# A change to a kernel

A Trainium2 kernel in raw Bass. Each change is traced through the code before it is run; then its result is given, and at the end why.

## The inputs

From the reference program:

~~~python
kernel_name = 'mk_adj_preln_d4_adj_r2_b262f6'
~~~

The reference program's inputs, by name, type and shape:

~~~text
x: float32 [128, 128, 128]
adj: float32 [128, 128]
L0_gnn_W1: float32 [256, 128]
L0_gnn_b1: float32 [256]
L0_gnn_g1: float32 [256]
L0_gnn_be1: float32 [256]
L0_gnn_W2: float32 [128, 256]
L0_gnn_b2: float32 [128]
L0_gnn_g2: float32 [128]
L0_gnn_be2: float32 [128]
L1_gnn_W_lin: float32 [128, 128]
L1_gnn_W_val: float32 [128, 128]
L1_gnn_a: float32 [4, 32]
L1_gnn_W_out: float32 [128, 128]
L1_gnn_src: int32 [256]
L1_gnn_dst: int32 [256]
L2_gnn_W1: float32 [128, 128]
L2_gnn_b1: float32 [128]
L2_gnn_W2: float32 [128, 128]
L2_gnn_b2: float32 [128]
L3_gnn_Wg0: float32 [128, 128]
L3_gnn_bg0: float32 [128]
L3_gnn_Wg1: float32 [128, 128]
L3_gnn_bg1: float32 [128]
L3_gnn_Wih: float32 [4, 512, 128]
L3_gnn_Whh: float32 [4, 512, 128]
L3_gnn_bih: float32 [4, 512]
L3_gnn_bhh: float32 [4, 512]
~~~

## The kernel

This version passes the check below. Parts that the changes do not touch are left out, as marked.

~~~python
from contextlib import ExitStack
import concourse.bass as bass
from concourse import mybir
F32 = mybir.dt.float32
F32R = mybir.dt.float32r
I32 = mybir.dt.int32
ALU = mybir.AluOpType
ACT = mybir.ActivationFunctionType
AX = mybir.AxisListType
P = 128
HID = 256
E = 256
# ... lines 13 to 25 left out
TINY = 1e-30
# ... lines 27 to 38 left out
        self.eng, self.sem, self.n, self.loop = eng, sem, 0, None
    def mark(self, ins):
        ins.then_inc(self.sem, 1)
        self.n += 1
    def sync(self, back=0):
        n = self.n - back
        self.eng.wait_ge(self.sem, n if self.loop is None else self.loop[0] * self.loop[1] + n)
# ... lines 46 to 48 left out
    def enter(self, turn, per, start=0):
# ... lines 50 to 55 left out
def at(turn, lane, lanes=LANES):
    return turn * lanes + lane + 1
def mark(k, lane):
    return k * PAIR + lane + 1
def piped(eng, stages, steps, run, link=None, per=0):
# ... lines 61 to 78 left out
def constants(nc, T, sem):
    iotas = sem("iotas")
    ident, SUB, LT = T["IAQ"][:, 0:P], T["SUB"], T["LT"]
    with nc.Block() as block:
        @block.gpsimd
        def _(pool):
# ... lines 85 to 88 left out
            nc.gpsimd.memset(T["ones"][:, :], 1.0)
            nc.gpsimd.memset(T["tiny"][:, :], TINY)
# ... lines 91 to 99 left out
            nc.gpsimd.affine_select(out=LT[:, :], in_=LT[:, :], compare_op=ALU.is_gt, fill=0.0, base=0,
# ... lines 101 to 116 left out
def root_refined(nc, link, y, a, r):
    link(nc.vector.reciprocal(r, y))
# ... lines 119 to 121 left out
def graph_matrices(nc, T, sb, pb, sem):
# ... lines 123 to 129 left out
    with nc.Block() as block:
        @block.vector
        def _(v):
# ... lines 133 to 139 left out
            link.mark(nc.vector.tensor_scalar(pos[:, :], s[:, 3:4], 0.0, None, ALU.is_gt))
            link.mark(nc.vector.tensor_scalar(deg[:, 0:1], s[:, 3:4], 1.0, None, ALU.add))
            nc.vector.tensor_scalar(deg[:, 1:2], s[:, 3:4], TINY, None, ALU.max).then_inc(deg_ready, 1)
            v.wait_ge(root, 1)
            root_refined(nc, link, di[:, :], deg[:, :], dr[:, :])
            link(nc.vector.reciprocal(di[:, :], di[:, :]))
# ... lines 146 to 158 left out
        def _(a):
            a.wait_ge(deg_ready, 1)
            nc.scalar.activation(di[:, :], deg[:, :], ACT.Sqrt).then_inc(root, 1)
        @block.tensor
        def _(p):
            nc.tensor.matmul(pa[0:1, 0:P], T["ones"][:, 0:1], adjT[:, :], start=True, stop=True).then_inc(sums, 1)
# ... lines 165 to 184 left out
                link(nc.vector.tensor_scalar(less[:, t, :], keyr[:, :], keyc[:, t:t + 1], None, ALU.is_lt))
            link(nc.vector.tensor_reduce(rank[:, :], less[:, :, :], AX.X, ALU.add))
            for t in range(ET):
                link.mark(nc.vector.tensor_scalar(perm[:, t, :], T["erow"][:, :], rank[:, t:t + 1], None, ALU.is_equal))
            link.sync()
            v.sem_inc(perm_ready, 1)
            v.wait_ge(sorted_rows, 1)
            link.mark(nc.vector.tensor_copy(SR[:, :], pr[:, 0, :]))
            link(nc.vector.tensor_copy(DR[:, :], pr[:, 1, :]))
            v.wait_ge(sorted_cols, 1)
            link(nc.vector.tensor_copy(SC[:, :, :], pc[:, 0:2 * ET]))
            link.mark(nc.vector.tensor_scalar(T["DT"][:, :], DR[:, :], T["jcol"][:, :], None, ALU.is_equal))
            nc.vector.tensor_scalar(srcT[:, :], SR[:, :], T["jcol"][:, :], None, ALU.is_equal).then_inc(src_hot, 1)
            v.wait_ge(src_hot, 1)
            link(nc.vector.tensor_tensor(T["GT"][:, :], srcT[:, :], T["DT"][:, :], ALU.add))
            for t in range(ET):
                link.mark(nc.vector.tensor_scalar(T["S"][:, t, :], T["erow"][:, 0:P], SC[:, t, 0:1], None, ALU.is_equal))
                link(nc.vector.tensor_scalar(hot[:, t, :], T["erow"][:, 0:P], SC[:, t, 1:2], None, ALU.is_equal))
            v.wait_ge(rows_picked, 1)
            link(nc.vector.tensor_tensor(picked[:, :, :], hot[:, :, :], pv[:, 0:ET * P].rearrange("p (t m) -> p t m", t=ET), ALU.mult))
            link(nc.vector.tensor_reduce(val[:, :], picked[:, :, :], AX.X, ALU.add))
            nc.vector.tensor_scalar(val[:, :], val[:, :], EPS_LOG, None, ALU.add).then_inc(val_ready, 1)
            link(nc.vector.tensor_tensor(same[:, 0:E - 1], SR[:, 0:E - 1], SR[:, 1:E], ALU.is_equal))
            link.mark(nc.vector.memset(T["keep"][:, 0, 0:1], 0.0))
            link.mark(nc.vector.memset(T["keep"][:, 1, E - 1:E], 0.0))
            link.mark(nc.vector.tensor_copy(T["keep"][:, 0, 1:E], same[:, 0:E - 1]))
            link(nc.vector.tensor_copy(T["keep"][:, 1, 0:E - 1], same[:, 0:E - 1]))
            link(nc.vector.tensor_scalar(T["far"][:, :, :], T["keep"][:, :, :], -1.0, FAR, ALU.add, ALU.mult))
            v.wait_ge(log_rows, 1)
            link.mark(nc.vector.tensor_copy(T["logw"][:, :], pl[:, 0:E]))
        @block.scalar
        def _(a):
            a.wait_ge(val_ready, 1)
            nc.scalar.activation(lv[:, :], val[:, :], ACT.Ln).then_inc(log_ready, 1)
        @block.tensor
        def _(p):
            p.wait_ge(perm_ready, 1)
            for w in range(2):
                for t in range(ET):
                    last = nc.tensor.matmul(pr[:, w, :], T["sdcol"][:, t, w:w + 1].broadcast_to([P, P]), perm[:, t, :],
                                            start=(t == 0), stop=(t == ET - 1))
            last.then_inc(sorted_rows, 1)
            for r in range(ET):
                for t in range(ET):
                    last = nc.tensor.matmul(pc[:, 2 * r:2 * r + 2], perm[:, t, r * P:(r + 1) * P], T["sdcol"][:, t, :],
                                            start=(t == 0), stop=(t == ET - 1))
            last.then_inc(sorted_cols, 1)
            p.wait_ge(src_hot, 1)
            for r in range(ET):
                last = nc.tensor.matmul(pv[:, r * P:(r + 1) * P], srcT[:, r * P:(r + 1) * P], T["adj"][:, :], start=True, stop=True)
            last.then_inc(rows_picked, 1)
            p.wait_ge(log_ready, 1)
            for r in range(ET):
                last = nc.tensor.matmul(pl[:, r * P:(r + 1) * P], lv[:, r:r + 1].broadcast_to([P, P]), ident, start=True, stop=True)
            last.then_inc(log_rows, 1)
def norm_tiles(sb, tag):
    return dict(st=sb(f"ln_st{tag}", [P, PAIR * GB, 6]), **{k: sb(f"ln_{k}{tag}", [P, PAIR * GB]) for k in ("s", "m", "q", "sd", "r", "b")})
def norm_statistics(nc, link, N, x, k):
    st = N["st"]
    for l in range(PAIR):
        for b in range(GB):
            link.mark(nc.vector.bn_stats(st[:, l * GB + b, :], x[:, bass.ds(of_pair(k, l) + b * P, P)]))
    link.sync()
    link.mark(nc.vector.tensor_tensor(N["s"][:, :], st[:, :, 1], st[:, :, 4], ALU.add))
    link.mark(nc.vector.tensor_tensor(N["sd"][:, :], st[:, :, 2], st[:, :, 5], ALU.add))
    link(nc.vector.tensor_tensor(N["m"][:, :], st[:, :, 1], st[:, :, 4], ALU.subtract))
    link(nc.vector.scalar_tensor_tensor(N["m"][:, :], N["m"][:, :], P / 4.0, N["m"][:, :], ALU.mult, ALU.mult))
    link(nc.vector.tensor_tensor(N["q"][:, :], N["sd"][:, :], N["m"][:, :], ALU.add))
    return nc.vector.tensor_scalar(N["q"][:, :], N["q"][:, :], 1.0 / P, EPS, ALU.mult, ALU.add)
NORM_STATISTICS = PAIR * GB + 5
NORM_SCALE = 5
def eigenvectors(nc, sb, pb, sem, T):
    IAQ, LT, ones, jcol, points, SUB = T["IAQ"], T["LT"], T["ones"], T["jcol"], T["points"], T["SUB"]
    ident, A, Qt = IAQ[:, 0:P], IAQ[:, P:2 * P], IAQ[:, 2 * P:3 * P]
    U, UT, tiny = T["U"], T["UT"], T["tiny"]
    hotrow = sb("hotrow", [P, 2 * P])
    xm = sb("xm", [P, 1]); c3 = sb("c3", [P, 3]); sgn = sb("sgn", [P, 1]); two = sb("two", [P, 1]); s2t = sb("s2t", [P, 1])
    beta = sb("beta", [P, 1]); mu = sb("mu", [P, 1]); rmu = sb("rmu", [P, 1]); mu0 = sb("mu0", [P, 1]); u = sb("u", [P, 1])
    nh = sb("nh", [P, 2]); nhinv = sb("nhinv", [P, 1]); utcol = sb("utcol", [P, 1])
    urow = sb("urow", [P, P])
# ... lines 265 to 271 stand in the diff
    REFLECTORS = P - 2
    HT = 6
    assert REFLECTORS % HT == 0
    PER = 20
    def nth(turn, r):
        return turn * HT + r
    with nc.Block() as block:
        @block.vector
        def _(v):
            link = Link(v, step)
            link.mark(nc.vector.memset(hotrow[:, :], 0.0))
            link.sync()
            link(nc.vector.memset(hotrow[:, P - 1:P], 1.0))
            v.sem_inc(q_ready, 1)
            v.sem_inc(a_ready, 1)
            def column_sums(r):
                nc.vector.scalar_tensor_tensor(c3[:, :], masks[:, r % 2, :], acol[:, 0:1], acol[:, :], ALU.mult, ALU.mult).then_inc(cols_ready, 1)
                nc.vector.tensor_tensor(xm[:, :], acol[:, 0:1], masks[:, r % 2, 0:1], ALU.mult).then_inc(xm_ready, 1)
            link.mark(nc.vector.memset(acol[:, 1:2], 1.0))
            link(nc.vector.tensor_copy(acol[:, 0:3:2], A[:, 0:1].broadcast_to([P, 2])))
            v.wait_ge(masks_ready, 1)
            column_sums(0)
            with v.Fori(0, REFLECTORS // HT) as turn:
                link.enter(turn, PER * HT)
# ... lines 296 to 311 stand in the diff
                    link.mark(nc.vector.tensor_tensor(u1[:, :], beta[:, :], nalpha[:, :], ALU.add))
                    link.sync(1)
                    link.mark(nc.vector.reciprocal(nh[:, 1:2], nh[:, 0:1]))
                    v.wait_ge(xrow_ready, nth(turn, r) + 1)
                    link.mark(nc.vector.scalar_tensor_tensor(urow[:, :], hotrow[:, bass.ds(turn * -HT + (P - 2 - r), P)], beta[:, :], pX[:, 0:P],
                                                             ALU.mult, ALU.subtract))
                    link.sync(1)
                    link(nc.vector.tensor_tensor(nhinv[:, :], nh[:, 1:2], two[:, :], ALU.mult))
                    v.wait_ge(u_ready, nth(turn, r) + 1)
                    link(nc.vector.tensor_tensor(utcol[:, :], u[:, :], nhinv[:, :], ALU.mult))
                    link.mark(nc.vector.tensor_tensor(ut2[:, :], utcol[:, :], nhinv[:, :], ALU.mult))
                    v.wait_ge(masks_ready, nth(turn, r) + 2)
                    v.wait_ge(prow_ready, nth(turn, r) + 1)
                    link.mark(nc.vector.tensor_tensor_reduce(out=junk[:, :], in0=pP[:, 0:P], in1=urow[:, :], scale=1.0,
                                                             scalar=0.0, op0=ALU.mult, op1=ALU.add, accum_out=dot[:, :]))
                    link.mark(nc.vector.scalar_tensor_tensor(a1[:, :], pP[:, nxt], utcol[:, :], A[:, nxt], ALU.mult, ALU.add))
                    v.wait_ge(pcol_ready, nth(turn, r) + 1)
                    link.mark(nc.vector.tensor_tensor(p2[:, :], pC[:, 0:1], nhinv[:, :], ALU.mult))
                    link.sync()
                    link(nc.vector.scalar_tensor_tensor(wcol[:, :], ut2[:, :], dot[:, :], p2[:, :], ALU.mult, ALU.add))
                    link(nc.vector.scalar_tensor_tensor(acol[:, 0:3:2], wcol[:, 0:1].broadcast_to([P, 2]), u1[:, :], a1[:, 0:1].broadcast_to([P, 2]),
                                                        ALU.mult, ALU.add))
                    column_sums(r + 1)
                    link(nc.vector.scalar_tensor_tensor(A1[:, :], pP[:, 0:P], utcol[:, :], A, ALU.mult, ALU.add))
                    nc.vector.scalar_tensor_tensor(A, urow[:, :], wcol[:, :], A1[:, :], ALU.mult, ALU.add).then_inc(a_ready, 1)
                    v.wait_ge(qrow_ready, nth(turn, r) + 1)
                    nc.vector.scalar_tensor_tensor(Qt, pQ[:, 0:P], utcol[:, :], Qt, ALU.mult, ALU.add).then_inc(q_ready, 1)
                link.leave(REFLECTORS // HT)
        @block.gpsimd
        def _(pool):
            def write(k, r):
                nc.gpsimd.tensor_copy(masks[:, r % 2, 0:3:2], LT[:, bass.ds(k, 2)]).then_inc(mask_step, 1)
                nc.gpsimd.tensor_copy(masks[:, r % 2, 1:2], ident[:, bass.ds(k + 1, 1)]).then_inc(mask_step, 1)
            write(0, 0)
            pool.wait_ge(mask_step, 2)
            pool.sem_inc(masks_ready, 1)
            with pool.Fori(0, REFLECTORS // HT) as turn:
                for r in range(HT):
                    pool.wait_ge(xm_ready, nth(turn, r) + 1)
                    pool.sem_inc(T["passed_p"], 1)
                    write(turn * HT + (r + 1), r + 1)
                    pool.wait_ge(mask_step, nth(turn, r) * 2 + 4)
                    pool.sem_inc(masks_ready, 1)
        @block.scalar
        def _(a):
# ... lines 357 to 370 stand in the diff
                    t.wait_ge(u_ready, nth(turn, r) + 1)
                    t.wait_ge(a_ready, nth(turn, r) + 1)
                    nc.tensor.matmul(pP[:, 0:P], u[:, :].broadcast_to([P, P]), A, start=True, stop=True).then_inc(prow_ready, 1)
                    nc.tensor.matmul(pC[:, 0:1], A, u[:, :], start=True, stop=True).then_inc(pcol_ready, 1)
                    t.wait_ge(q_ready, nth(turn, r) + 1)
                    nc.tensor.matmul(pQ[:, 0:P], u[:, :].broadcast_to([P, P]), Qt, start=True, stop=True).then_inc(qrow_ready, 1)
    TD = sb("TD", [P, 2 * P]); TE = sb("TE", [P, 2 * P]); ae = sb("ae", [P, P]); rad = sb("rad", [P, P])
    up = sb("up", [P, P]); dn = sb("dn", [P, P]); lim = sb("lim", [P, 8])
    d = sb("d", [P, P]); e = sb("e", [P, P]); ne2 = sb("ne2", [P, P])
    x = sb("shifts", [P, POINTS]); lo = sb("lo", [P, 1]); w = sb("w", [P, 1])
    signs = sb("signs", [P, 2, SEG + 1, 2, POINTS], BF16); turned = sb("turned", [P, SEG, 2, POINTS], BF16)
    plus = sb("plus", [P, P], BF16); minus = sb("minus", [P, P], BF16)
    prod = sb("prod", [P, 2, POINTS]); meet = sb("meet", [P, 2, POINTS]); total = sb("total", [P, POINTS]); mcount = sb("mcount", [P, 1])
    steps = sb("steps", [P, POINTS]); started = sb("started", [P, P]); owed = sb("owed", [P, 1]); owedrow = sb("owedrow", [P, P]); blocks = sb("blocks", [P, 1])
    R = sb("R", [P, 2, SEG + 2, 2, POINTS]); resc = sb("resc", [P, 2, POINTS]); lam = sb("lam", [P, 1])
    R2 = sb("R2", [P, NSEG, SEG + 2, 2]); a2 = sb("a2", [P, P, 2]); n2 = sb("n2", [P, P, 2]); g2 = sb("g2", [P, 2]); h2b = sb("h2b", [P, 2])
    rz = sb("rz", [P, NSEG, SEG + 2, 2]); rho = sb("rho", [P, P, 2]); rr = sb("rr", [P, P, 2])
    gam = sb("gam", [P, P]); gmin = sb("gmin", [P, 1]); pre = sb("pre", [P, P]); oh = sb("oh", [P, P])
    mdn = sb("mdn", [P, P]); mup = sb("mup", [P, P]); z1 = sb("z1", [P, P]); z2 = sb("z2", [P, P]); z = sb("z", [P, P])
    nz = sb("nz", [P, 1]); rn = sb("rn", [P, 1]); sq = sb("sq", [P, P])
    sg, zt, ZT = urow, junk, A1
    mass = sb("mass", [P, 6]); cut = sb("cut", [P, 8]); ns = sb("ns", [P, 1])
    masked_ready = sem("masked_ready"); rows_ready = sem("rows_ready"); norm_ready = sem("norm_ready"); root_ready = sem("root_ready")
    z_ready = sem("z_ready"); zt_ready = sem("zt_ready"); ztc_ready = sem("ztc_ready"); u_done = sem("u_done")
    step2 = sem("eig_step2")
    HALF = P // 2
    SEGS = HALF // SEG
    COARSE = 4.0 / (P * POINTS)
    pD = [pb(f"pD{h}", [P, 512]) for h in range(2)]
    segment_ready = sem("segment_ready"); signed = sem("signed"); differed = sem("differed"); turned_ready = sem("turned_ready"); summed = sem("summed")
    steps_ready = sem("steps_ready"); steps_kept = sem("steps_kept"); started_ready = sem("started_ready"); found = sem("found")
    per_pass = 4 + 4 * HALF + 4 * (SEGS - 1) + 6
    with nc.Block() as block:
        @block.vector
        def _(v):
            link = Link(v, step2)
            link.mark(nc.vector.tensor_tensor(TD[:, 0:P], A, ident, ALU.mult))
            nc.vector.tensor_tensor(TD[:, P:2 * P], A, SUB[:, :], ALU.mult).then_inc(masked_ready, 1)
            v.wait_ge(rows_ready, 1)
            link(nc.vector.tensor_copy(TE[:, :], pP[:, 0:2 * P]))
            link(nc.vector.scalar_tensor_tensor(ae[:, :], TE[:, P:2 * P], -1.0, TE[:, P:2 * P], ALU.mult, ALU.max))
            link(nc.vector.tensor_copy(rad[:, 0:1], ae[:, 0:1]))
            link(nc.vector.tensor_tensor(rad[:, 1:P], ae[:, 1:P], ae[:, 0:P - 1], ALU.add))
            link.mark(nc.vector.tensor_tensor(up[:, :], TE[:, 0:P], rad[:, :], ALU.add))
            link(nc.vector.tensor_tensor(dn[:, :], TE[:, 0:P], rad[:, :], ALU.subtract))
            link.mark(nc.vector.tensor_reduce(lim[:, 0:1], up[:, :], AX.X, ALU.max))
            link(nc.vector.tensor_reduce(lim[:, 1:2], dn[:, :], AX.X, ALU.min))
            link(nc.vector.tensor_tensor(lim[:, 2:3], lim[:, 0:1], lim[:, 1:2], ALU.add))
            link(nc.vector.tensor_scalar(lim[:, 3:4], lim[:, 2:3], 0.5, None, ALU.mult))
            link(nc.vector.tensor_tensor(lim[:, 4:5], lim[:, 0:1], lim[:, 1:2], ALU.subtract))
            link(nc.vector.tensor_scalar(lim[:, 5:6], lim[:, 4:5], 0.2500001, TINY, ALU.mult, ALU.max))
            link(nc.vector.reciprocal(lim[:, 6:7], lim[:, 5:6]))
            link.mark(nc.vector.tensor_scalar(d[:, :], TE[:, 0:P], lim[:, 3:4], lim[:, 6:7], ALU.subtract, ALU.mult))
            link(nc.vector.tensor_scalar(e[:, :], TE[:, P:2 * P], lim[:, 6:7], None, ALU.mult))
            link(nc.vector.tensor_tensor(ne2[:, :], e[:, :], e[:, :], ALU.mult))
            link(nc.vector.tensor_scalar(ne2[:, :], ne2[:, :], 1e-20, -1.0, ALU.max, ALU.mult))
            link.mark(nc.vector.tensor_scalar(owed[:, :], jcol[:, :], -2.0, 2.0 * P, ALU.mult, ALU.add))
            link.mark(nc.vector.tensor_scalar(owedrow[:, :], T["erow"][:, 0:P], -2.0, 2.0 * P, ALU.mult, ALU.add))
            link.mark(nc.vector.tensor_copy(plus[:, :], ident))
            link.mark(nc.vector.tensor_scalar(minus[:, :], ident, -1.0, None, ALU.mult))
            link.mark(nc.vector.tensor_scalar(lo[:, :], jcol[:, :], POINTS * COARSE, -2.0, ALU.mult, ALU.add))
            link.mark(nc.vector.memset(w[:, :], COARSE))
            link.sync()
            def counted(turn, offsets):
                link.mark(nc.vector.memset(R[:, 0, 0, :, :], 0.0))
                link.mark(nc.vector.memset(R[:, 0, 1, :, :], 1.0))
                link(nc.vector.tensor_scalar(x[:, :], offsets, w[:, :], lo[:, :], ALU.mult, ALU.add))
                for i in range(HALF):
                    t, seg = i % SEG, i // SEG
                    Rs = R[:, seg % 2, :, :, :]
                    for k, row in enumerate((i, P - 1 - i)):
                        if k and t:
                            link.sync(1)
                        link.mark(nc.vector.scalar_tensor_tensor(prod[:, k, :], x[:, :], d[:, row:row + 1], Rs[:, t + 1, k, :], ALU.subtract, ALU.mult))
                    for k, row in enumerate((i - 1, P - 1 - i)):
                        off = ne2[:, row:row + 1] if i else 0.0
                        link.sync(1)
                        link.mark(nc.vector.scalar_tensor_tensor(Rs[:, t + 2, k, :], Rs[:, t, k, :], off, prod[:, k, :], ALU.mult, ALU.add))
                    if t < SEG - 1:
                        link.sync(1)
                        continue
                    link.sync()
                    if seg < SEGS - 1:
                        v.sem_inc(segment_ready, 1)
                        link(nc.vector.tensor_reduce(resc[:, :, :], Rs[:, t + 1:t + 3, :, :].rearrange("p t k n -> p k n t"), AX.X, ALU.max, apply_absolute_value=True))
                        link(nc.vector.tensor_scalar(resc[:, :, :], resc[:, :, :], TINY, None, ALU.max))
                        link(nc.vector.reciprocal(resc[:, :, :], resc[:, :, :]))
# ... lines 458 to 472 left out
            link(nc.vector.tensor_copy(steps[:, :], pM[:, 0:POINTS]))
# ... lines 474 to 476 left out
            link(nc.vector.tensor_scalar(prod[:, 0, :], pS[:, 0:POINTS], owed[:, :], None, ALU.is_ge))
            link(nc.vector.tensor_reduce(mcount[:, :], prod[:, 0, :], AX.X, ALU.add))
            link(nc.vector.scalar_tensor_tensor(lo[:, :], mcount[:, :], w[:, :], blocks[:, :], ALU.mult, ALU.add))
            with v.Fori(1, PASSES) as turn:
# ... lines 481 to 483 left out
                link(nc.vector.tensor_scalar(prod[:, 0, :], pC[:, 0:POINTS], owed[:, :], None, ALU.is_ge))
# ... lines 485 to 495 left out
            for i in range(P):
# ... lines 497 to 500 left out
                if t == SEG - 1 and i < P - 1:
                    link(nc.vector.tensor_reduce(g2[:, :], R2[:, s, t + 1:t + 3, :].rearrange("p t k -> p k t"), AX.X, ALU.max, apply_absolute_value=True))
                    link(nc.vector.tensor_scalar(g2[:, :], g2[:, :], TINY, None, ALU.max))
                    link(nc.vector.reciprocal(h2b[:, :], g2[:, :]))
                    link(nc.vector.tensor_tensor(R2[:, s + 1, 0, :], R2[:, s, t + 1, :], h2b[:, :], ALU.mult))
                    link(nc.vector.tensor_tensor(R2[:, s + 1, 1, :], R2[:, s, t + 2, :], h2b[:, :], ALU.mult))
            link(nc.vector.tensor_scalar(rz[:, :, :, :], R2[:, :, :, :], 0.0, TINY, ALU.is_equal, ALU.mult))
            link(nc.vector.tensor_tensor(rz[:, :, :, :], R2[:, :, :, :], rz[:, :, :, :], ALU.add))
            for s in range(NSEG):
                link.mark(nc.vector.reciprocal(rr[:, s * SEG:(s + 1) * SEG, :], rz[:, s, 1:SEG + 1, :]))
# ... lines 511 to 514 left out
            link.mark(nc.vector.reciprocal(rr[:, :, :], rho[:, :, :]))
# ... lines 516 to 535 left out
            link(nc.vector.reciprocal(rn[:, :], rn[:, :]))
            link(nc.vector.tensor_scalar(z[:, :], z[:, :], rn[:, :], None, ALU.mult))
            link.mark(nc.vector.tensor_tensor(sq[:, :], z[:, :], z[:, :], ALU.mult))
            link(nc.vector.tensor_scalar(sg[:, :], e[:, :], 0.0, 2.0, ALU.is_ge, ALU.mult))
# ... lines 540 to 544 left out
            link(nc.vector.tensor_scalar(mass[:, :], mass[:, :], 0.5, None, ALU.is_gt))
# ... lines 546 to 551 left out
            for s in (cut[:, 6:7], cut[:, 7:8], zt[:, 63:64]):
                link(nc.vector.tensor_scalar(pick[:, 1:2], s, s, DEFLATED * DEFLATED, ALU.mult, ALU.is_gt))
# ... lines 554 to 559 left out
            nc.vector.tensor_copy(ZT[:, :], pS[:, 0:P]).then_inc(ztc_ready, 1)
# ... lines 561 to 565 left out
        def _(a):
# ... lines 567 to 578 left out
            nc.scalar.activation(rn[:, :], nz[:, :], ACT.Sqrt).then_inc(root_ready, 1)
        @block.tensor
        def _(t):
            t.wait_ge(masked_ready, 1)
            nc.tensor.matmul(pP[:, 0:2 * P], ones[:, :], TD[:, :], start=True, stop=True).then_inc(rows_ready, 1)
# ... lines 584 to 600 left out
            nc.tensor.matmul(pM[:, 0:POINTS], T["DIF"][:, :], total[:, :], start=True, stop=True).then_inc(steps_kept, 1)
            t.wait_ge(started_ready, 2)
            nc.tensor.matmul(pX[:, 0:1], started[:, :], ones[:, 0:1], start=True, stop=True)
            nc.tensor.matmul(pS[:, 0:POINTS], started[:, :], steps[:, :], start=True, stop=True).then_inc(found, 1)
# ... lines 605 to 607 left out
            nc.tensor.transpose(pS[:, 0:P], z[:, :], ident).then_inc(zt_ready, 1)
# ... lines 609 to 611 left out
def normalise(nc, N, x, h, k, lane):
    for b in range(GB):
        r = lane * GB + b
        last = nc.scalar.activation(h[lane][:, b * P:(b + 1) * P], x[:, bass.ds(of_pair(k, lane) + b * P, P)],
                                    ACT.Relu, bias=N["b"][:, r:r + 1], scale=N["r"][:, r:r + 1])
    return last
def norm_scale(nc, link, N):
    root_refined(nc, link, N["sd"][:, :], N["q"][:, :], N["m"][:, :])
    link(nc.vector.reciprocal(N["r"][:, :], N["sd"][:, :]))
    return nc.vector.scalar_tensor_tensor(N["b"][:, :], N["s"][:, :], -0.5, N["r"][:, :], ALU.mult, ALU.mult)
def batchnorm_affine(nc, v, link, stats, dst, gamma, beta, bias, parts, var_ready, sd_ready, tmp):
# ... lines 623 to 628 left out
    link(nc.vector.reciprocal(tmp["r"][:, 0:parts], tmp["sd"][:, 0:parts]))
    for k in range(parts):
        link(nc.vector.tensor_tensor(tmp["m"][:, k:k + 1], mv[:, 2 * k:2 * k + 1], bias[:, k:k + 1], ALU.add))
        link(nc.vector.tensor_tensor(dst[:, 0, k:k + 1], tmp["r"][:, k:k + 1], gamma[:, k:k + 1], ALU.mult))
        link(nc.vector.tensor_tensor(tmp["m"][:, k:k + 1], bias[:, k:k + 1], tmp["m"][:, k:k + 1], ALU.subtract))
        link(nc.vector.scalar_tensor_tensor(dst[:, 1, k:k + 1], tmp["m"][:, k:k + 1], dst[:, 0, k:k + 1],
                                            beta[:, k:k + 1], ALU.mult, ALU.add))
def aggregate(nc, T, N, B, h, sem):
    x, big, st = T["x"], T["big"], T["st"]
    step = sem("p1_step")
    S = {n: sem(f"p1_{n}") for n in ("var", "sd", "scale", "h", "agg", "kept", "w1", "read")}
    products, sums = B[PAIR:], B[:PAIR]
    with nc.Block() as block:
# ... lines 642 to 663 left out
        def _(a):
            def run(k, name):
# ... lines 666 to 670 left out
                if name == "root":
                    a.wait_ge(S["var"], k + 1)
                    nc.scalar.activation(N["sd"][:, :], N["q"][:, :], ACT.Sqrt).then_inc(S["sd"], 1)
# ... lines 674 to 698 left out
def perceptron(nc, T, B, f, sb, sem):
# ... lines 700 to 703 left out
    with nc.Block() as block:
# ... lines 705 to 720 left out
        def _(a):
            a.wait_ge(var_ready, 2)
            nc.scalar.activation(tmp["sd"][:, 0:2], tmp["q"][:, 0:2], ACT.Sqrt).then_inc(sd_ready, 1)
            a.wait_ge(affine, 1)
            with a.Fori(0, TURNS) as i:
                for l in range(LANES):
                    a.wait_ge(w1_ready, at(i, l))
                    for k in range(2):
                        last = nc.scalar.activation(f[l][k][:, :], B[l][:, k, :], ACT.Relu, bias=T["bn1"][:, 1, k:k + 1],
# ... lines 730 to 745 left out
def scores(nc, T, N, B, lane, sb, sem, scratch):
# ... lines 747 to 749 left out
    S = {n: sem(f"p3_{n}") for n in ("y", "yT", "var", "sd", "scale", "h", "hT", "hTk", "qv", "qa", "qd", "z", "zk", "leak", "s", "sk", "stored")}
# ... lines 751 to 757 left out
    with nc.Block() as block:
# ... lines 759 to 791 left out
        def _(a):
            a.wait_ge(bn_var, 1)
            nc.scalar.activation(tmp["sd"][:, 0:1], tmp["q"][:, 0:1], ACT.Sqrt).then_inc(bn_sd, 1)
            def run(k, name):
                if name == "root":
                    a.wait_ge(S["var"], k + 1)
                    nc.scalar.activation(N["sd"][:, :], N["q"][:, :], ACT.Sqrt).then_inc(S["sd"], 1)
# ... lines 799 to 865 left out
def softmax(nc, T, B, lane, sem, scratch):
# ... lines 867 to 870 left out
    with nc.Block() as block:
# ... lines 872 to 875 left out
        def _(v):
# ... lines 877 to 895 left out
            link(nc.vector.reciprocal(r[:, :, :], m[:, :, :]))
# ... lines 897 to 911 left out
def layers(nc, T, N, B, lane, sb, sem):
# ... lines 913 to 915 left out
    S = {n: sem(f"p5_{n}") for n in names}
# ... lines 917 to 923 left out
    with nc.Block() as block:
        @block.vector
        def _(v):
# ... lines 927 to 938 left out
            def biased(k, done, kept, banks, dst, bias):
                for l in range(PAIR):
                    v.wait_ge(S[done], mark(k, l))
                    nc.vector.tensor_tensor(dst[l][:, :].rearrange("p (b d) -> p b d", b=GB), banks[l][:, 0, :].rearrange("p (b d) -> p b d", b=GB),
                                            bias[:, :, :].broadcast_to([P, GB, P]), ALU.add).then_inc(S[kept], 1)
# ... lines 944 to 982 left out
        def _(a):
            def keep(k, done, kept, banks, bank, dst, func=ACT.Copy, bias=0.0):
                for l in range(PAIR):
# ... lines 986 to 988 left out
                    nc.scalar.activation(dst(l), banks[l][:, bank, :], func, bias=bias).then_inc(S[kept], 1)
            def root(k, n):
                a.wait_ge(S[f"var{n + 1}"], k + 1)
                nc.scalar.activation(N[n]["sd"][:, :], N[n]["q"][:, :], ACT.Sqrt).then_inc(S[f"sd{n + 1}"], 1)
# ... lines 993 to 1046 left out
                                last = nc.tensor.matmul(outer[l][:, 0, b * P:(b + 1) * P], va[l][:, t, b * P:(b + 1) * P], T["S"][:, t, :],
                                                        start=(t == 0), stop=(t == ET - 1))
# ... lines 1049 to 1075 left out
def lstms(nc, T, pb, sb, sem, out):
    x, big, ident = T["x"], T["big"], T["IAQ"][:, 0:P]
    Wx, Wh, bias = T["Wih"], T["Whh"], T["lbias"]
# ... lines 1079 to 1092 left out
    GATE = {"i": 0, "f": 1, "g": 2, "o": 3}
# ... lines 1094 to 1103 left out
    with nc.Block() as block:
# ... lines 1105 to 1158 left out
        def _(a):
            def gate(q, l, n, skip):
                return nc.scalar.activation(g[l][GATE[q]][:, 0:n], G[l][:, GATE[q], 0:n], ACT.Tanh if q == "g" else ACT.Sigmoid,
                                            bias=bias[:, (skip - 1) * 4 + GATE[q]:(skip - 1) * 4 + GATE[q] + 1])
# ... lines 1163 to 1228 left out
def build(nc, D, scratch, out):
    with ExitStack() as ctx:
        def sb(name, shape, dt=F32):
            return ctx.enter_context(nc.sbuf_tensor(name, shape, dt))
        def sem(name):
            return ctx.enter_context(nc.semaphore(name))
# ... lines 1235 to 1240 left out
        T |= {n: e_(n, s, dt) for n, s, dt in (
            ("SUB", [P, P], F32), ("LT", [P, P], F32),
            ("ones", [P, P], F32), ("tiny", [P, 1], F32), ("icol", [P, ET], I32), ("irow", [P, E], I32), ("jcol", [P, 1], F32),
# ... lines 1244 to 1364 left out
~~~

## The check

Each version is built for the chip and then run in the instruction-level simulator with its race detector on. The run must end, and the outputs must be finite and agree with the reference within bounds. A version can fail by a data race, a semaphore race, a deadlock, NaN or inf, wrong values, a read of memory that it has not written, or a refusal by the build. The simulator fills memory that was never written with NaN and refuses most reads of bytes that still belong to an earlier tile.

## Change 1, to the kernel above

~~~diff
--- before.py
+++ after.py
@@ -265,7 +265,7 @@
     A1 = sb("A1", [P, P]); ut2 = sb("ut2", [P, 1]); dot = sb("dot", [P, 1]); p2 = sb("p2", [P, 1]); wcol = sb("wcol", [P, 1]); a1 = sb("a1", [P, 1]); acol = sb("acol", [P, 3]); masks = sb("masks", [P, 2, 3]); nalpha = sb("nalpha", [P, 1]); u1 = sb("u1", [P, 1])
     junk = sb("junk", [P, P])
     pS = pb("pS", [P, 512]); pP = pb("pP", [P, 512]); pC = pb("pC", [P, 512]); pQ = pb("pQ", [P, 512]); pM = pb("pM", [P, 512]); pX = pb("pX", [P, 512])
-    cols_ready = sem("cols_ready"); sums_ready = sem("sums_ready"); mu_ready = sem("mu_ready"); mass_ready = sem("mass_ready")
+    cols_ready = sem("cols_ready"); sums_ready = sem("sums_ready"); mu_ready = sem("mu_ready");
     xm_ready = sem("xm_ready"); xrow_ready = sem("xrow_ready"); u_ready = sem("u_ready"); prow_ready = sem("prow_ready")
     pcol_ready = sem("pcol_ready"); qrow_ready = sem("qrow_ready"); step = sem("eig_step")
     masks_ready = sem("masks_ready"); mask_step = sem("mask_step"); a_ready = sem("a_ready"); q_ready = sem("q_ready")
@@ -296,16 +296,17 @@
                 for r in range(HT):
                     k = turn * HT + r
                     e1, nxt = masks[:, r % 2, 1:2], bass.ds(k + 1, 1)
-                    v.wait_ge(sums_ready, nth(turn, r) + 1)
-                    link.mark(nc.vector.tensor_scalar(two[:, :], pS[:, 2:3], 0.0, None, ALU.is_gt))
-                    link.mark(nc.vector.tensor_scalar(s2t[:, :], pS[:, 0:1], TINY, None, ALU.add))
-                    link.mark(nc.vector.tensor_scalar(nalpha[:, :], pS[:, 1:2], -1.0, None, ALU.mult))
-                    link.mark(nc.vector.tensor_scalar(sgn[:, :], pS[:, 1:2], 0.0, -1.0, ALU.is_ge, ALU.mult))
                     v.wait_ge(a_ready, nth(turn, r) + 1)
                     v.wait_ge(q_ready, nth(turn, r) + 1)
                     v.wait_ge(mu_ready, nth(turn, r) + 1)
-                    link(nc.vector.reciprocal(rmu[:, :], mu[:, :]))
-                    link(nc.vector.scalar_tensor_tensor(rmu[:, :], rmu[:, :], pS[:, 0:1], mu[:, :], ALU.mult, ALU.add))
+                    link.mark(nc.vector.reciprocal(rmu[:, :], mu[:, :]))
+                    link.mark(nc.vector.tensor_scalar(sgn[:, :], pS[:, 1:2], 0.0, -1.0, ALU.is_ge, ALU.mult))
+                    link.sync(1)
+                    link.mark(nc.vector.scalar_tensor_tensor(rmu[:, :], rmu[:, :], pS[:, 0:1], mu[:, :], ALU.mult, ALU.add))
+                    link.mark(nc.vector.tensor_scalar(s2t[:, :], pS[:, 0:1], TINY, None, ALU.add))
+                    link.mark(nc.vector.tensor_scalar(nalpha[:, :], pS[:, 1:2], -1.0, None, ALU.mult))
+                    link.mark(nc.vector.tensor_scalar(two[:, :], pS[:, 2:3], 0.0, None, ALU.is_gt))
+                    link.sync(3)
                     link(nc.vector.scalar_tensor_tensor(beta[:, :], sgn[:, :], 0.5, rmu[:, :], ALU.add, ALU.mult))
                     nc.vector.scalar_tensor_tensor(u[:, :], e1, beta[:, :], xm[:, :], ALU.mult, ALU.subtract).then_inc(u_ready, 1)
                     link.mark(nc.vector.scalar_tensor_tensor(nh[:, 0:1], pS[:, 1:2], beta[:, :], s2t[:, :], ALU.mult, ALU.subtract))
@@ -357,14 +358,13 @@
             nc.scalar.activation(mu0[:, :], tiny[:, :], ACT.Sqrt)
             with a.Fori(0, REFLECTORS // HT) as turn:
                 for r in range(HT):
-                    a.wait_ge(mass_ready, nth(turn, r) + 1)
-                    nc.scalar.activation(mu[:, :], pM[:, 0:1], ACT.Sqrt, bias=tiny[:, :]).then_inc(mu_ready, 1)
+                    a.wait_ge(sums_ready, nth(turn, r) + 1)
+                    nc.scalar.activation(mu[:, :], pS[:, 0:1], ACT.Sqrt, bias=tiny[:, :]).then_inc(mu_ready, 1)
         @block.tensor
         def _(t):
             with t.Fori(0, REFLECTORS // HT) as turn:
                 for r in range(HT):
                     t.wait_ge(cols_ready, nth(turn, r) + 1)
-                    nc.tensor.matmul(pM[:, 0:1], ones[:, :], c3[:, 0:1], start=True, stop=True).then_inc(mass_ready, 1)
                     nc.tensor.matmul(pS[:, 0:3], ones[:, :], c3[:, :], start=True, stop=True).then_inc(sums_ready, 1)
                     t.wait_ge(xm_ready, nth(turn, r) + 1)
                     nc.tensor.matmul(pX[:, 0:P], xm[:, :].broadcast_to([P, P]), ident, start=True, stop=True).then_inc(xrow_ready, 1)
~~~

### Trace

1. The diff, hunk by hunk.
   - Hunk 1: drops the semaphore `mass_ready`; leaves a trailing `;`.
   - Hunk 2: the vector trip head. The `sums_ready` wait goes. `two`, `s2t`, `nalpha` and `sgn` (all reading PSUM `pS`) move below the `mu_ready` wait. Two `link(...)` calls become `link.mark` with `link.sync(1)` and `link.sync(3)`.
   - Hunk 3, scalar: waits on `sums_ready` instead of `mass_ready`, and reads `pS[:, 0:1]` instead of `pM[:, 0:1]`.
   - Hunk 3, tensor: the `pM` matmul and its `mass_ready` increment go.

2. Names. `mass_ready` was incremented by the removed matmul and awaited by the removed scalar wait; both uses vanish together. No other printed line names it; the tile `mass` is a different name. The omitted lines cannot be checked. The trailing semicolon is legal Python. `pM` is still allocated, and the later printed use writes it first: `nc.tensor.matmul(pM[:, 0:POINTS], ... start=True, stop=True).then_inc(steps_kept, 1)`.

3. Is the value the same? Before, `pM[:, 0:1]` was `ones` transposed times `c3[:, 0:1]`. Now `pS[:, 0:3]` is `ones` transposed times `c3[:, :]`, whose column 0 is the same sum over 128 partitions. `start=True` overwrites it every trip. Scalar reading fp32 PSUM is a legal operand, and the bias `tiny` is as before. `mu` keeps its value.

4. Does the vector engine still read `pS` only after the matmul wrote it? The chain is: matmul `.then_inc(sums_ready, 1)`; scalar `a.wait_ge(sums_ready, nth(turn, r) + 1)`; the activation `.then_inc(mu_ready, 1)`; vector `v.wait_ge(mu_ready, nth(turn, r) + 1)`. Each increment sits on the producing instruction, which fires at completion. On trip 0 both waits want 1; on trip 63, 64; on trip 125, 126. Each semaphore has one increment per trip, so an early satisfaction would need a later trip's matmul, which step 6 rules out. All `pS` reads on vector now stand below the `mu_ready` wait, so the dropped wait is covered transitively.

5. Now scalar and vector both read one PSUM bank. The Trainium skill's PSUM page says that even read against read by two engines on the same bank and quadrant raises a collision. Can they overlap? In trip r the scalar read finishes before `mu_ready` reaches r+1, and vector touches `pS` only afterwards: `sgn`, the second `rmu`, `s2t`, `nalpha`, `two`, then `nh[:, 0:1]`. The other direction is the scalar read of trip r+1 against vector's late reads of trip r. The scalar read needs `sums_ready` at r+2, hence the matmul of trip r+1, hence `cols_ready` at r+2, which comes from `column_sums(r + 1)`. Before that call stands a bare `link.sync()` after `p2`, which awaits every mark issued so far, among them `nh[:, 0:1]` and `two`. So the bank changes hands in a strict order: tensor, scalar, vector, tensor.

6. The tensor write of `pS` in trip r+1 against the scalar read of trip r: the write waits for `cols_ready` at r+2; vector raised it after passing `mu_ready` at r+1, so the scalar read is complete. While scalar reads `pS`, the tensor engine may run the `pX` matmul, a separate `pb` tensor of 512 fp32, which is a whole 2 KiB bank. No collision there.

7. The link counts. `Link.__call__` is not printed; its use elsewhere, alongside `mark` and `sync`, fits a mark followed by a full sync. Take base b at the trip's start. `reciprocal` is b+1 and `sgn` is b+2; `link.sync(1)` waits for b+1, so the reciprocal has finished. Then `rmu` (b+3) reads `rmu` safely. `s2t` is b+4, `nalpha` b+5, `two` b+6; `link.sync(3)` waits for b+3, covering `sgn` and the second `rmu`. Can a later instruction's increment stand in for an earlier one? The skill's TensorE page calls the vector queue strict FIFO, and all these marks come from that one queue, so b+3 means the first three are done. `beta` then reads `sgn` and `rmu` correctly.

8. Are the three trailing marks awaited before their readers? `link(... beta ...)` is mark b+7 with a full sync, so b+4 to b+6 are awaited too. `nh[:, 0:1]` reads `s2t`, `u1` reads `nalpha` and `nhinv` reads `two`, all after that point.

9. `PER = 20` must match the marks per trip. Head: `rmu`, `sgn`, `rmu`, `s2t`, `nalpha`, `two`, `beta` make 7. Then `nh0`, `u1`, `nh1`, `urow`, `nhinv`, `utcol`, `ut2`, `junk`, `a1`, `p2`, `wcol`, `acol`, `A1` make 13. The sum is 20, as before (the old head also had 7). Six trips give 120 per turn, agreeing with `link.enter(turn, PER * HT)`.

10. Overwrites from one trip to the next. `rmu`, `sgn`, `s2t`, `nalpha` and `two` are last read by `beta`, `nh0`, `u1` and `nhinv` of the former trip, all marked and awaited by the bare `link.sync()`. `mu` is overwritten by scalar only after the next `sums_ready`, so after that same sync, and vector's two readers of `mu` are b+1 and b+3. `c3` is rewritten by `column_sums(r + 1)` after `v.wait_ge(prow_ready, ...)`. That count comes from a matmul issued after the `pS` one, and the skill says matmuls complete in program order.

11. Deadlock? On trip 0, `column_sums(0)` raises `cols_ready` to 1 before the loop; tensor runs `pS`, scalar makes `mu_ready` 1, and `a_ready` and `q_ready` already hold 1 from the preamble. Vector proceeds to `u_ready`, tensor to `pP`, `pC`, `pQ`. On a middle trip, tensor needs `pQ` of the former trip, for which `q_ready` was raised one trip earlier. Vector's `qrow_ready` wait does not depend on `pS` of the next trip. The last trip uses counts of 126, all supplied. There is no cycle.

12. Weighing. No fault was found. The riskiest new access is scalar's read of `pS`, a bank vector also reads. It is closed on one side by `v.wait_ge(mu_ready, nth(turn, r) + 1)`, and on the other by the bare `link.sync()` ahead of `column_sums(r + 1)`. The remaining doubt is an unseen use of `mass_ready`. The forecast is that the version should pass.

Verdict before the run: it passes the check (chance of passing: 95 in 100).

### Result

The version passed the check. It also gave the right result on a Trainium2 chip.

## Why change 1 passed

A near version failed with a data race:

~~~text
PsumBankConflict: PSUM bank conflict (core 0): Activation READ(eig_pS) and the earlier DVE READ(eig_pS) both use PSUM bank 0, partitions 0-31, and nothing orders them: the earlier instruction is DVE instruction #69 and engine Activation is only synchronized with DVE instructions through #64.
Prior Instruction I-339 : DVE TensorScalarPtr out=[dt.float32@eig_sgn_set:[[1, 128], [1, 1]]] in=[dt.float32@eig_pS_set+1:[[512, 128], [1, 1]], 0, -1] op0=AluOpType.is_ge reverse0=False op1=AluOpType.mult reverse1=False apply_transpose=False is_tensor_scalar_addr=False is_scalar_tensor_tensor=False is_tensor_tensor_scan=False negate_second_output=False  update:S[eig_step]++1
[cut]
~~~

From that version to this one:

~~~diff
--- before.py
+++ after.py
@@ -297,14 +297,15 @@
                     k = turn * HT + r
                     e1, nxt = masks[:, r % 2, 1:2], bass.ds(k + 1, 1)
-                    v.wait_ge(sums_ready, nth(turn, r) + 1)
-                    link.mark(nc.vector.tensor_scalar(two[:, :], pS[:, 2:3], 0.0, None, ALU.is_gt))
-                    link.mark(nc.vector.tensor_scalar(s2t[:, :], pS[:, 0:1], TINY, None, ALU.add))
-                    link.mark(nc.vector.tensor_scalar(nalpha[:, :], pS[:, 1:2], -1.0, None, ALU.mult))
-                    link.mark(nc.vector.tensor_scalar(sgn[:, :], pS[:, 1:2], 0.0, -1.0, ALU.is_ge, ALU.mult))
                     v.wait_ge(a_ready, nth(turn, r) + 1)
                     v.wait_ge(q_ready, nth(turn, r) + 1)
                     v.wait_ge(mu_ready, nth(turn, r) + 1)
-                    link(nc.vector.reciprocal(rmu[:, :], mu[:, :]))
-                    link(nc.vector.scalar_tensor_tensor(rmu[:, :], rmu[:, :], pS[:, 0:1], mu[:, :], ALU.mult, ALU.add))
+                    link.mark(nc.vector.reciprocal(rmu[:, :], mu[:, :]))
+                    link.mark(nc.vector.tensor_scalar(sgn[:, :], pS[:, 1:2], 0.0, -1.0, ALU.is_ge, ALU.mult))
+                    link.sync(1)
+                    link.mark(nc.vector.scalar_tensor_tensor(rmu[:, :], rmu[:, :], pS[:, 0:1], mu[:, :], ALU.mult, ALU.add))
+                    link.mark(nc.vector.tensor_scalar(s2t[:, :], pS[:, 0:1], TINY, None, ALU.add))
+                    link.mark(nc.vector.tensor_scalar(nalpha[:, :], pS[:, 1:2], -1.0, None, ALU.mult))
+                    link.mark(nc.vector.tensor_scalar(two[:, :], pS[:, 2:3], 0.0, None, ALU.is_gt))
+                    link.sync(3)
                     link(nc.vector.scalar_tensor_tensor(beta[:, :], sgn[:, :], 0.5, rmu[:, :], ALU.add, ALU.mult))
                     nc.vector.scalar_tensor_tensor(u[:, :], e1, beta[:, :], xm[:, :], ALU.mult, ALU.subtract).then_inc(u_ready, 1)
~~~

It holds because PSUM tensor `pS` now has two reading engines that never overlap. The scalar engine reads `pS[:, 0:1]` in the `ACT.Sqrt` activation, which then raises `mu_ready`. Every vector read of `pS` in the trip stands below `v.wait_ge(mu_ready, nth(turn, r) + 1)`. The other direction, scalar's next read against vector's late reads, is closed by the bare `link.sync()` after `p2`, ahead of `column_sums(r + 1)`, which raises `cols_ready` and so lets the next `pS` matmul and scalar read happen.

The near version kept `two`, `s2t`, `nalpha` and `sgn` directly after `v.wait_ge(sums_ready, ...)`. Scalar waits for the same semaphore, so both engines may read the bank at once. The message names this pair: the Activation read of `eig_pS` and the DVE `is_ge` that writes `eig_sgn`, bank 0, partitions 0-31, "nothing orders them". Moving the four reads below `mu_ready` removes it.

The deciding rule, that two engines may not touch one PSUM bank and quadrant at once, reads included, comes from the Trainium skill's PSUM page; the message agrees. In the kernel before the change, scalar read `pM`, a separate PSUM tensor, which protected those early vector reads.

The trace in hindsight. The forecast was right. Step 5 decided it: it named the read-against-read collision and closed both directions with `mu_ready` and the bare `link.sync()`. One detail in step 11 is loose: not every count of the last trip is 126, since `v.wait_ge(masks_ready, nth(turn, r) + 2)` wants 127 there, which the one increment before the loop and the 126 in it supply. The other steps hold. Recounted: the head has 7 marks and the rest 13, which gives the 20 of `PER`; `link.sync(1)` waits for b+1 and `link.sync(3)` for b+3. Step 7 inferred the unprinted `Link.__call__` from its use. Step 2 left open an unseen use of `mass_ready`; the passing build settles that. The chip run gave the right result on its own account.

To carry over. When an engine is pointed at a PSUM bank that another engine also reads, check that each reader's accesses are ordered against the other's in both directions, since a shared wait on the producer's semaphore orders neither reader against the other.
